# Alternating the PSUM bank of the Q transposes between bank 3 and the FFN's first up-projection bank

A Trainium2 kernel in raw Bass, reviewed for correctness before it was run.

## The reference

~~~python
import numpy as np
import jax
import jax.numpy as jnp
def _softmax(x, axis=-1):
    return jax.nn.softmax(x, axis=axis)
def _gelu(x):
    return jax.nn.gelu(x, approximate=True)
def _silu(x):
    return jax.nn.silu(x)
def _sigmoid(x):
    return jax.nn.sigmoid(x)
def _layernorm(x, axis=-1, eps=1e-05):
    m = jnp.mean(x, axis=axis, keepdims=True)
    v = jnp.var(x, axis=axis, keepdims=True)
    return (x - m) / jnp.sqrt(v + eps)
def _scatter_add(tgt, idx, src, axis=0):
    return tgt.at[idx].add(src)
def _segment_sum(src, seg, n):
    return jax.ops.segment_sum(src, seg, n)
kernel_name = 'mk_prb_d1_jaxref_r8_b76f73'
def setup_inputs(seed: int=0):
    np.random.seed(seed)
    _w = jnp.asarray
    def _L0_attn_setup():
        import jax, jax.numpy as jnp
        import numpy as np
        D_MODEL = 128
        D_STATE = 128
        EXPAND = 2
        HEADDIM = 64
        NGROUPS = 1
        D_INNER = EXPAND * D_MODEL
        NHEADS = D_INNER // HEADDIM
        N_ANGLES = D_STATE // 2 // 2
        CHUNK = 64
        DT_MIN, DT_MAX, DT_FLOOR, A_FLOOR = (0.001, 0.1, 0.0001, 0.0001)
        EPS = 1e-05
        BATCH, SEQLEN = (2, 256)
        def _rope(t, theta):
            na = theta.shape[-1]
            x1, x2, rest = (t[..., :na], t[..., na:2 * na], t[..., 2 * na:])
            c, s = (jnp.cos(theta), jnp.sin(theta))
            return jnp.concatenate([x1 * c - x2 * s, x1 * s + x2 * c, rest], axis=-1)
        def _rmsnorm(t, w):
            var = jnp.mean(t * t, axis=-1, keepdims=True)
            return t * jax.lax.rsqrt(var + EPS) * w
        def _forward(u, W_in, W_out, dt_bias, B_bias, C_bias, B_norm_w, C_norm_w, D):
            b, L, _ = u.shape
            proj = u @ W_in
            sizes = [D_INNER, D_INNER, D_STATE * NGROUPS, D_STATE * NGROUPS, NHEADS, NHEADS, NHEADS, N_ANGLES]
            z, x, Bg, Cg, dd_dt, dd_A, trap, angles = jnp.split(proj, np.cumsum(sizes)[:-1], axis=-1)
            z = z.reshape(b, L, NHEADS, HEADDIM)
            x = x.reshape(b, L, NHEADS, HEADDIM)
            a = jnp.minimum(-jax.nn.softplus(dd_A), -A_FLOOR)
            dt = jax.nn.softplus(dd_dt + dt_bias)
            adt = a * dt
            theta = jnp.cumsum(angles[:, :, None, :] * dt[..., None], axis=1)
            Bn = _rmsnorm(Bg, B_norm_w)
            Cn = _rmsnorm(Cg, C_norm_w)
            K = _rope(Bn[:, :, None, :] + B_bias, theta)
            Q = _rope(Cn[:, :, None, :] + C_bias, theta)
            beta = jax.nn.sigmoid(trap)
            g1 = beta * dt
            dt_prev = jnp.pad(dt[:, :-1], ((0, 0), (1, 0), (0, 0)))
            g2 = (1.0 - beta) * jnp.exp(adt) * dt_prev
            Kp = jnp.pad(K[:, :-1], ((0, 0), (1, 0), (0, 0), (0, 0)))
            xp = jnp.pad(x[:, :-1], ((0, 0), (1, 0), (0, 0), (0, 0)))
            nc = L // CHUNK
            ch = lambda t: t.reshape(b, nc, CHUNK, *t.shape[2:])
            Qc, Kc, Kpc, xc, xpc = (ch(Q), ch(K), ch(Kp), ch(x), ch(xp))
            g1c, g2c, adtc = (ch(g1), ch(g2), ch(adt))
            ell = jnp.cumsum(adtc, axis=2)
            decay = jnp.exp(ell[:, :, :, None, :] - ell[:, :, None, :, :])
            mask = jnp.tril(jnp.ones((CHUNK, CHUNK), bool))
            decay = jnp.where(mask[None, None, :, :, None], decay, 0.0)
            S1 = jnp.einsum('bcihn,bcjhn->bcijh', Qc, Kc) * g1c[:, :, None, :, :] * decay
            S2 = jnp.einsum('bcihn,bcjhn->bcijh', Qc, Kpc) * g2c[:, :, None, :, :] * decay
            y_intra = jnp.einsum('bcijh,bcjhp->bcihp', S1, xc) + jnp.einsum('bcijh,bcjhp->bcihp', S2, xpc)
            dec_end = jnp.exp(ell[:, :, -1:, :] - ell)
            Wsum = jnp.einsum('bcjh,bcjhp,bcjhn->bchpn', g1c * dec_end, xc, Kc) + jnp.einsum('bcjh,bcjhp,bcjhn->bchpn', g2c * dec_end, xpc, Kpc)
            chunk_decay = jnp.exp(ell[:, :, -1, :])
            def step(Hprev, inp):
                wc, cd = inp
                return (cd[:, :, None, None] * Hprev + wc, Hprev)
            H0 = jnp.zeros((b, NHEADS, HEADDIM, D_STATE), u.dtype)
            _, Hprevs = jax.lax.scan(step, H0, (jnp.moveaxis(Wsum, 1, 0), jnp.moveaxis(chunk_decay, 1, 0)))
            Hprevs = jnp.moveaxis(Hprevs, 0, 1)
            y_inter = jnp.einsum('bcihn,bcih,bchpn->bcihp', Qc, jnp.exp(ell), Hprevs)
            y = (y_intra + y_inter).reshape(b, L, NHEADS, HEADDIM)
            y = y + D[None, None, :, None] * x
            y = y * jax.nn.silu(z)
            return y.reshape(b, L, D_INNER) @ W_out
        key = jax.random.key(seed)
        ks = jax.random.split(key, 4)
        d_in_proj = 2 * D_INNER + 2 * D_STATE * NGROUPS + 3 * NHEADS + N_ANGLES
        u = jax.random.normal(ks[0], (BATCH, SEQLEN, D_MODEL), jnp.float32)
        W_in = jax.random.normal(ks[1], (D_MODEL, d_in_proj), jnp.float32) * 0.02
        W_out = jax.random.normal(ks[2], (D_INNER, D_MODEL), jnp.float32) * 0.02
        _dt = jnp.exp(jax.random.uniform(ks[3], (NHEADS,), jnp.float32) * (np.log(DT_MAX) - np.log(DT_MIN)) + np.log(DT_MIN))
        _dt = jnp.maximum(_dt, DT_FLOOR)
        dt_bias = _dt + jnp.log(-jnp.expm1(-_dt))
        return dict(u=u, W_in=W_in, W_out=W_out, dt_bias=dt_bias, B_bias=jnp.ones((NHEADS, D_STATE), jnp.float32), C_bias=jnp.ones((NHEADS, D_STATE), jnp.float32), B_norm_w=jnp.ones((D_STATE,), jnp.float32), C_norm_w=jnp.ones((D_STATE,), jnp.float32), D=jnp.ones((NHEADS,), jnp.float32))
    _L0_attn_in = _L0_attn_setup()
    def _L0_ffn_setup():
        import jax, jax.numpy as jnp
        import numpy as np
        B, N, D, F, E, K = (4, 256, 128, 512, 16, 2)
        EPS = 1e-05
        key = jax.random.key(seed)
        ks = jax.random.split(key, 6)
        scaled = lambda k, shape, fan: jax.random.normal(k, shape, jnp.float32) / np.float32(np.sqrt(fan))
        return {'x': jax.random.normal(ks[0], (B, N, D), jnp.float32), 'Wr': scaled(ks[1], (D, E), D), 'br': jnp.zeros((E,), jnp.float32), 'W1': scaled(ks[2], (E, D, F), D), 'W3': scaled(ks[3], (E, D, F), D), 'W2': scaled(ks[4], (E, F, D), F), 'gamma': jnp.ones((E, D), jnp.float32), 'beta': jnp.zeros((E, D), jnp.float32)}
    _L0_ffn_in = _L0_ffn_setup()
    _d = {'L0_attn_u': _L0_attn_in['u'], 'L0_attn_W_in': _L0_attn_in['W_in'], 'L0_attn_W_out': _L0_attn_in['W_out'], 'L0_attn_dt_bias': _L0_attn_in['dt_bias'], 'L0_attn_B_bias': _L0_attn_in['B_bias'], 'L0_attn_C_bias': _L0_attn_in['C_bias'], 'L0_attn_B_norm_w': _L0_attn_in['B_norm_w'], 'L0_attn_C_norm_w': _L0_attn_in['C_norm_w'], 'L0_attn_D': _L0_attn_in['D'], 'L0_ffn_Wr': _L0_ffn_in['Wr'], 'L0_ffn_br': _L0_ffn_in['br'], 'L0_ffn_W1': _L0_ffn_in['W1'], 'L0_ffn_W3': _L0_ffn_in['W3'], 'L0_ffn_W2': _L0_ffn_in['W2'], 'L0_ffn_gamma': _L0_ffn_in['gamma'], 'L0_ffn_beta': _L0_ffn_in['beta']}
    _x0 = _d['L0_attn_u']
    _d['L0_attn_u'] = jax.random.normal(jax.random.fold_in(jax.random.key(seed), 1), (4, 512, 128), dtype=_x0.dtype)
    del _x0
    return _d
def reference(L0_attn_u, L0_attn_W_in, L0_attn_W_out, L0_attn_dt_bias, L0_attn_B_bias, L0_attn_C_bias, L0_attn_B_norm_w, L0_attn_C_norm_w, L0_attn_D, L0_ffn_Wr, L0_ffn_br, L0_ffn_W1, L0_ffn_W3, L0_ffn_W2, L0_ffn_gamma, L0_ffn_beta):
    def _L0_attn_ref(u, W_in, W_out, dt_bias, B_bias, C_bias, B_norm_w, C_norm_w, D):
        import jax, jax.numpy as jnp
        import numpy as np
        D_MODEL = 128
        D_STATE = 128
        EXPAND = 2
        HEADDIM = 64
        NGROUPS = 1
        D_INNER = EXPAND * D_MODEL
        NHEADS = D_INNER // HEADDIM
        N_ANGLES = D_STATE // 2 // 2
        CHUNK = 64
        DT_MIN, DT_MAX, DT_FLOOR, A_FLOOR = (0.001, 0.1, 0.0001, 0.0001)
        EPS = 1e-05
        BATCH, SEQLEN = (2, 256)
        def _rope(t, theta):
            na = theta.shape[-1]
            x1, x2, rest = (t[..., :na], t[..., na:2 * na], t[..., 2 * na:])
            c, s = (jnp.cos(theta), jnp.sin(theta))
            return jnp.concatenate([x1 * c - x2 * s, x1 * s + x2 * c, rest], axis=-1)
        def _rmsnorm(t, w):
            var = jnp.mean(t * t, axis=-1, keepdims=True)
            return t * jax.lax.rsqrt(var + EPS) * w
        def _forward(u, W_in, W_out, dt_bias, B_bias, C_bias, B_norm_w, C_norm_w, D):
            b, L, _ = u.shape
            proj = u @ W_in
            sizes = [D_INNER, D_INNER, D_STATE * NGROUPS, D_STATE * NGROUPS, NHEADS, NHEADS, NHEADS, N_ANGLES]
            z, x, Bg, Cg, dd_dt, dd_A, trap, angles = jnp.split(proj, np.cumsum(sizes)[:-1], axis=-1)
            z = z.reshape(b, L, NHEADS, HEADDIM)
            x = x.reshape(b, L, NHEADS, HEADDIM)
            a = jnp.minimum(-jax.nn.softplus(dd_A), -A_FLOOR)
            dt = jax.nn.softplus(dd_dt + dt_bias)
            adt = a * dt
            theta = jnp.cumsum(angles[:, :, None, :] * dt[..., None], axis=1)
            Bn = _rmsnorm(Bg, B_norm_w)
            Cn = _rmsnorm(Cg, C_norm_w)
            K = _rope(Bn[:, :, None, :] + B_bias, theta)
            Q = _rope(Cn[:, :, None, :] + C_bias, theta)
            beta = jax.nn.sigmoid(trap)
            g1 = beta * dt
            dt_prev = jnp.pad(dt[:, :-1], ((0, 0), (1, 0), (0, 0)))
            g2 = (1.0 - beta) * jnp.exp(adt) * dt_prev
            Kp = jnp.pad(K[:, :-1], ((0, 0), (1, 0), (0, 0), (0, 0)))
            xp = jnp.pad(x[:, :-1], ((0, 0), (1, 0), (0, 0), (0, 0)))
            nc = L // CHUNK
            ch = lambda t: t.reshape(b, nc, CHUNK, *t.shape[2:])
            Qc, Kc, Kpc, xc, xpc = (ch(Q), ch(K), ch(Kp), ch(x), ch(xp))
            g1c, g2c, adtc = (ch(g1), ch(g2), ch(adt))
            ell = jnp.cumsum(adtc, axis=2)
            decay = jnp.exp(ell[:, :, :, None, :] - ell[:, :, None, :, :])
            mask = jnp.tril(jnp.ones((CHUNK, CHUNK), bool))
            decay = jnp.where(mask[None, None, :, :, None], decay, 0.0)
            S1 = jnp.einsum('bcihn,bcjhn->bcijh', Qc, Kc) * g1c[:, :, None, :, :] * decay
            S2 = jnp.einsum('bcihn,bcjhn->bcijh', Qc, Kpc) * g2c[:, :, None, :, :] * decay
            y_intra = jnp.einsum('bcijh,bcjhp->bcihp', S1, xc) + jnp.einsum('bcijh,bcjhp->bcihp', S2, xpc)
            dec_end = jnp.exp(ell[:, :, -1:, :] - ell)
            Wsum = jnp.einsum('bcjh,bcjhp,bcjhn->bchpn', g1c * dec_end, xc, Kc) + jnp.einsum('bcjh,bcjhp,bcjhn->bchpn', g2c * dec_end, xpc, Kpc)
            chunk_decay = jnp.exp(ell[:, :, -1, :])
            def step(Hprev, inp):
                wc, cd = inp
                return (cd[:, :, None, None] * Hprev + wc, Hprev)
            H0 = jnp.zeros((b, NHEADS, HEADDIM, D_STATE), u.dtype)
            _, Hprevs = jax.lax.scan(step, H0, (jnp.moveaxis(Wsum, 1, 0), jnp.moveaxis(chunk_decay, 1, 0)))
            Hprevs = jnp.moveaxis(Hprevs, 0, 1)
            y_inter = jnp.einsum('bcihn,bcih,bchpn->bcihp', Qc, jnp.exp(ell), Hprevs)
            y = (y_intra + y_inter).reshape(b, L, NHEADS, HEADDIM)
            y = y + D[None, None, :, None] * x
            y = y * jax.nn.silu(z)
            return y.reshape(b, L, D_INNER) @ W_out
        return _forward(u, W_in, W_out, dt_bias, B_bias, C_bias, B_norm_w, C_norm_w, D)
    def _L0_ffn_ref(x, Wr, br, W1, W3, W2, gamma, beta):
        import jax, jax.numpy as jnp
        import numpy as np
        B, N, D, F, E, K = (4, 256, 128, 512, 16, 2)
        EPS = 1e-05
        b, n, d = x.shape
        e = Wr.shape[1]
        xf = x.reshape(-1, d)
        logits = xf @ Wr + br
        probs = jax.nn.softmax(logits, axis=-1)
        vals, idx = jax.lax.top_k(probs, K)
        w = vals / vals.sum(axis=-1, keepdims=True)
        combine = jnp.zeros((xf.shape[0], e), x.dtype)
        for k in range(K):
            combine = combine + w[:, k:k + 1] * jax.nn.one_hot(idx[:, k], e, dtype=x.dtype)
        out = jnp.zeros_like(xf)
        for ei in range(e):
            h = jax.nn.silu(xf @ W1[ei]) * (xf @ W3[ei])
            y = h @ W2[ei]
            mu = y.mean(axis=-1, keepdims=True)
            var = ((y - mu) ** 2).mean(axis=-1, keepdims=True)
            y = (y - mu) * jax.lax.rsqrt(var + EPS) * gamma[ei] + beta[ei]
            out = out + combine[:, ei:ei + 1] * y
        return out.reshape(b, n, d)
    x = L0_attn_u
    xn = _layernorm(x, axis=-1)
    x = x + _L0_attn_ref(xn, L0_attn_W_in, L0_attn_W_out, L0_attn_dt_bias, L0_attn_B_bias, L0_attn_C_bias, L0_attn_B_norm_w, L0_attn_C_norm_w, L0_attn_D) + _L0_ffn_ref(xn, L0_ffn_Wr, L0_ffn_br, L0_ffn_W1, L0_ffn_W3, L0_ffn_W2, L0_ffn_gamma, L0_ffn_beta)
    return x
_drawn_inputs = setup_inputs
def setup_inputs(seed=0):
    import zlib
    import numpy as np
    out = dict(_drawn_inputs(seed))
    spreads = {'L0_attn_B_bias': (1.0, 0.6),
     'L0_attn_C_bias': (1.0, 0.6),
     'L0_attn_B_norm_w': (1.0, 0.6),
     'L0_attn_C_norm_w': (1.0, 0.6),
     'L0_attn_D': (1.0, 0.6),
     'L0_ffn_br': (0.0, 0.1),
     'L0_ffn_gamma': (1.0, 0.2),
     'L0_ffn_beta': (0.0, 0.1)}
    factors = {}
    for name, (base, spread) in spreads.items():
        noise = np.random.default_rng([zlib.crc32(name.encode()), seed]).standard_normal(out[name].shape)
        drawn = base * np.exp(spread * noise) if base else spread * noise
        out[name] = jnp.asarray(drawn.astype(out[name].dtype))
    for name, factor in factors.items():
        out[name] = (out[name] * factor).astype(out[name].dtype)
    return out
~~~

## The kernel before

This version passed the check below.

Parts that the change does not touch are left out, as marked.

~~~python
import concourse.bass as bass
from concourse import mybir
from contextlib import ExitStack
def build(nc, A_u, A_Win, A_Wout, A_dtb, A_Bb, A_Cb, A_Bw, A_Cw, A_D, A_Wr, A_br, A_W1, A_W3, A_W2,
          A_gamma, A_beta, A_out):
    fp32, bf16, fp16, i32 = mybir.dt.float32, mybir.dt.bfloat16, mybir.dt.float16, mybir.dt.int32
    ALU = mybir.AluOpType
    ACT = mybir.ActivationFunctionType
    X = mybir.AxisListType.X
    P = 128
    NBATCH, SEQ, DM = A_u.shape
    NT = NBATCH * SEQ // P
    TB = SEQ // P
    T = NT * P
    NH, DS = A_Bb.shape
    DI = A_Wout.shape[0]
    HD = DI // NH
    NA = (A_Win.shape[1] - 2 * DI - 2 * DS - 3 * NH)
    NE, _, F = A_W1.shape
    FC = F // P
    TOPK = 2
    NQ = TOPK * NT
    ZX, BC = 2 * DI, 2 * DS
    NARROW = 3 * NH + NA + NE
    WIDE = ZX + BC
    H = P // 2
    HALVES = (TOPK * T - NE) // H + NE
    NFULL = TOPK * T // P
    NMIX = NE // 2
    assert HALVES - 2 * NFULL <= 2 * NMIX
    NB = NFULL + NMIX
    NU = NFULL + 2 * NMIX
    DUMP = 1 + TOPK * T
    NRES = DUMP + NB * P
    SETS = 4
    HALF = 3
    SLOTS = 2 * HALF
    FIVE, MIXED = 5, 2
    assert T <= 2048 and NA == 32
    assert NB == FIVE * NMIX and 2 * NB == FIVE * NT
    PRE = 8480
    RESTS = 7
    WARM = 6
    WARM_ROUTING = 3
    ARMS = (4, 5, 7)
    THETA = (4, 5, 7, 3)
    ARMS_READ = (7, 8, 6, 0)
    CUT = (0, 1, 3, 2)
    Z_BANKS = (6, 7, 2, 3, 4, 5, 6, 7)
    EPS = 1e-5
    A_FLOOR = 1e-4
    SUMMED = 8
    ROWS = ((8, 10), (10, 12), (12, 14), (14, 16))
    MAGIC = 1.5 * 2.0 ** 23
    INV_2PI = 0.15915494309189535
    TWO_PI = 6.2831845
    HALF_PI = 1.5707963267948966
    TINY = 1e-37
    NEG = -1e30
    xn_dram = nc.dram_tensor("xn_dram", [T, DM], fp32, kind="Internal").ap()
    l_dram = nc.dram_tensor("l_dram", [NT, NH * P], fp32, kind="Internal").ap()
    e_dram = nc.dram_tensor("e_dram", [NT, NH * P], fp32, kind="Internal").ap()
    res_dram = nc.dram_tensor("res_dram", [NRES, DM], fp32, kind="Internal").ap()
    ctx = ExitStack()
    with ctx:
        def sb(name, shape, dt=fp32):
            return ctx.enter_context(nc.sbuf_tensor(name, shape, dt))
        def sem(name):
            return ctx.enter_context(nc.semaphore(name))
        def sems(name, n):
            return [sem(f"{name}{j}") for j in range(n)]
        bank = [ctx.enter_context(nc.psum_tensor(f"bank{i}", [P, 512], fp32)) for i in range(8)]
        w_up = sb("w_up", [P, SETS, 2, F])
# ... lines 74 to 82 left out
        dskip = sb("dskip", [P, NH])
        ident = sb("ident", [P, P])
        iota_e = sb("iota_e", [P, NE])
        mhalf = sb("mhalf", [P, NT])
# ... lines 87 to 101 left out
        rms = sb("rms", [P, 2])
        kq = sb("kq", [P, 2, NH, DS])
        ang = sb("ang", [P, NH * NA])
        trig = sb("trig", [P, 2, NH, NA])
        rot = sb("rot", [P, 4, 2, NH, NA])
        flat_rot = rot[:, :, :, :, :].rearrange("p r q h n -> p (r q h n)")
        kqT = sb("kqT", [P, 2, NH * P])
        sd = sb("sd", [P, NH, P])
        bn_kq = sd[:, 0:2, :]
# ... lines 111 to 138 left out
        def scratch(shape, dt=fp32):
# ... lines 140 to 142 left out
            flat = pre[:, :]
            words = n if dt not in (bf16, fp16) else (n + 1) // 2
            v = flat[:, used[0]:used[0] + words]
            used[0] += words
# ... lines 147 to 150 left out
            if len(shape) == 4:
                v = v.rearrange("p (a b c) -> p a b c", b=shape[2], c=shape[3])
            return v
        low = scratch([P, P])
        ones = scratch([P, P])
# ... lines 156 to 218 left out
        both_h = scratch([P, NT, NE], bf16)
        lane_h = (kqT[:, :, :].rearrange("p q c -> p (q c)").bitcast(fp16).rearrange("p (t l) -> p t l", l=P),
                  flat_rot.bitcast(fp16).rearrange("p (t l) -> p t l", l=P))
        row_h = blk[:, :, :].rearrange("p s d -> p (s d)")[:, 0:NQ * NB // 2].bitcast(fp16)\
            .rearrange("p (q b) -> p q b", b=NB)
        cut_ = [kq[:, q, :, :].rearrange("p h n -> p (h n)") for q in range(2)]
        assert used[0] <= PRE, used[0]
        x_in = sems("x_in", NBATCH)
        win_in, small_in, rest_in, xn_out, l_out = (sem(n) for n in (
            "win_in", "small_in", "rest_in", "xn_out", "l_out"))
        e_out = sem("e_out")
        l_in, e_in = sems("l_in", len(ROWS)), sems("e_in", 2)
        consts_set, later_set, pool_step, dve_step, act_step = (sem(n) for n in (
            "consts_set", "later_set", "pool_step", "dve_step", "act_step"))
        var_ready, rstd_ready, xnA_ready, xnV_ready, xnT_psum, xnT_ready, nar_psum, nar_ready = (sem(n) for n in (
            "var_ready", "rstd_ready", "xnA_ready", "xnV_ready", "xnT_psum", "xnT_ready", "nar_psum", "nar_ready"))
        spt_ready, spe_ready, spu_ready, spl_ready, spr_ready, bete_ready, bet1_ready = (sem(n) for n in (
            "spt_ready", "spe_ready", "spu_ready", "spl_ready", "spr_ready", "bete_ready", "bet1_ready"))
        adt_ready, L_psum, L_exp, L_copied, lrow_ready, erow_ready, bet_ready, betn_psum, omb_ready, turns_ready, theta_psum, theta_ready = (
            sem(n) for n in ("adt_ready", "L_psum", "L_exp", "L_copied", "lrow_ready", "erow_ready", "bet_ready", "betn_psum", "omb_ready",
                             "turns_ready", "theta_psum", "theta_ready"))
        top_in, top_out, both_ready, pos_psum, hot_ready, perm_psum, expert_ready, expert_psum, dtp_ready = (sem(n) for n in (
            "top_in", "top_out", "both_ready", "pos_psum", "hot_ready", "perm_psum", "expert_ready", "expert_psum",
            "dtp_ready"))
        pos_used, gidx_ready, sidx_ready, blk_e_ready = (sem(n) for n in (
            "pos_used", "gidx_ready", "sidx_ready", "blk_e_ready"))
        z_psum, z_ready, turns_cut, lg_read, tot_psum = (sem(n) for n in (
            "z_psum", "z_ready", "turns_cut", "lg_read", "tot_psum"))
        g_ready, lng_ready, wstate_ready, lnw_ready, rows_cut, arm_psum, decay_ready, own_ready, decay_done = (
            sem(n) for n in ("g_ready", "lng_ready", "wstate_ready", "lnw_ready", "rows_cut", "arm_psum", "decay_ready", "own_ready",
                             "decay_done"))
        names = ("x_psum bc_psum sq_done ms_ready rms_ready k0_ready q0_ready ang_ready"
                 " trig_ready xd_ready rot_dve rot_pool k_rot kT_psum qT_psum kT_ready qT_ready"
                 " score_psum sd_ready x_ready xs_ready gate_ready qs_ready inter_psum intra_psum state_psum bcw_ready"
                 " state_dec state_ready y_ready out_psum acc_done")
        s = {n: sem(n) for n in names.split()}
        fnames = ("blkT_psum blkT_ready h1_psum h3_psum gl_ready hm_ready y_psum"
                  " st_ready mv_ready ve_ready rstd_ready yc_ready res_ready turned_psum turned")
        f = {n: sem("f_" + n) for n in fnames.split()}
        blk_in, gam_in, res_out = sems("f_blk_in", SLOTS), sems("f_gam_in", SLOTS), sems("f_res_out", SLOTS)
        up_in, w2_in = sems("f_up_in", SETS), sems("f_w2_in", SETS)
        res_in = sems("res_in", 4)
        second_ready, fin_ready, fin_step, out_done = (sem(n) for n in (
            "second_ready", "fin_ready", "fin_step", "out_done"))
        PARTS = (0, 4, 9, 13, NT)
        BY_ACT = (0, 1)
        block = ctx.enter_context(nc.Block())
        def bc(ap, n, k):
            v = ap.unsqueeze(k + 1)
            shape = list(v.shape)
            shape[k + 1] = n
            return v.to_broadcast(shape)
        def nth(b, of):
            return b // of + 1
        def exists(b):
            return 0 <= b < NB
        def mixed(b):
            return 0 <= b < NB and b % FIVE == MIXED
        def mixes(b):
            return max(0, (b + FIVE - 1 - MIXED) // FIVE)
        def entry(b):
            return NFULL + mixes(b) if mixed(b) else b - mixes(b)
        def sets(b):
            u = b + mixes(b)
            return (u, u + 1) if mixed(b) else (u,)
        def user(u):
            return [b for b in range(NB) if u in sets(b)][0]
        def expert(u):
            b = user(u)
            return NFULL + 2 * mixes(b) + u - sets(b)[0] if mixed(b) else entry(b)
        def gammas(b):
            return sum(64 if mixed(c) else 32 for c in range(b % SLOTS, b + 1, SLOTS))
        def again(eng, sem_, v):
            if v > 0:
                eng.wait_ge(sem_, v)
        def blocks_of(t):
            b0 = FIVE * (t // 2) + 2 * (t % 2)
            return list(range(b0, b0 + 2 + t % 2))
        def weave(iteration):
            for t in range(NT + 1):
                iteration(t, t < NT, t > 0, (blocks_of(t) + [None])[0:3])
        def wait_xn(eng, t):
            b = t // TB
            if b in BY_ACT:
                eng.wait_ge(xnA_ready, BY_ACT.index(b) * TB + t % TB + 1)
            else:
                eng.wait_ge(xnV_ready, (b - len(BY_ACT)) * TB + t % TB + 1)
        @block.sync
        def _(sp_):
            x_v = A_u.rearrange("b (j p) d -> p (b j) d", p=P)
            for b in range(NBATCH):
                sp_.dma_start(acc[:, b * TB:(b + 1) * TB, :], x_v[:, b * TB:(b + 1) * TB, :])\
# ... lines 311 to 329 left out
            def load(u):
# ... lines 331 to 338 left out
                again(sp_, f["res_ready"], b - SLOTS + 1)
                lo, hi = (part * H, (part + 1) * H) if mixed(b) else (0, P)
                for v, w in ((gam, A_gamma), (shift_y, A_beta)):
                    sp_.dma_start(v[lo:hi, b % SLOTS, :], w[bass.ds(e, 1), :].to_broadcast([hi - lo, DM]))\
# ... lines 343 to 362 left out
            for t in range(NT):
                for b in blocks_of(t):
                    if t >= 2 and b == blocks_of(t)[0]:
                        load_row(t)
                    for u in sets(b):
# ... lines 368 to 386 left out
        def _(pool):
            g = nc.gpsimd
            n = [0]
            def link(ins):
                n[0] += 1
                ins.then_inc(pool_step, 1)
                pool.wait_ge(pool_step, n[0])
            for m, v in ((ident, 0.0), (ones, 1.0), (tri, 1.0), (low, 1.0), (shift, 0.0), (wrap, 0.0),
                         (mhalf, -0.5), (ident_h, 0.0), (ones_h, 1.0), (tri_h, 1.0), (half_pi, HALF_PI)):
                last = g.memset(m[:, :], v)
            g.memset(neg_h[:, :, :], 0.0)
            link(g.iota(iota_e[:, :], [[1, NE]], base=0, channel_multiplier=0, allow_small_or_imprecise_dtypes=True))
            for m, cmp, fill, b0, cm, step in (
                    (ident, ALU.not_equal, 1.0, 0, 1, -1), (ident_h, ALU.not_equal, 1.0, 0, 1, -1),
                    (tri, ALU.is_ge, 0.0, 0, -1, 1), (tri_h, ALU.is_ge, 0.0, 0, -1, 1),
                    (low, ALU.is_gt, 0.0, 0, 1, -1), (shift, ALU.not_equal, 1.0, -1, 1, -1),
# ... lines 403 to 407 left out
            for b in range(NBATCH):
                c = slice(b * TB, (b + 1) * TB)
                pool.wait_ge(var_ready, b + 1)
                if b in BY_ACT:
                    link(g.tensor_tensor(rx[:, c], vx[:, c], mhalf[:, c], ALU.pow))
                    g.tensor_tensor(nmr[:, c], negm[:, c], rx[:, c], ALU.mult).then_inc(rstd_ready, 1)
                else:
                    g.tensor_tensor(rx[:, c], vx[:, c], mhalf[:, c], ALU.pow).then_inc(rstd_ready, 1)
            g.iota(at_full, [[0, 1]], base=0, channel_multiplier=1, allow_small_or_imprecise_dtypes=True)
# ... lines 417 to 478 left out
            def gather(b):
                if not exists(b):
                    return
                again(pool, f["blkT_psum"], b - SLOTS + 1)
                g.indirect_dma_start(out=blk[:, b % SLOTS, :], out_offset=None, in_=xn_dram,
# ... lines 484 to 494 left out
            def rot_sine(t):
# ... lines 496 to 499 left out
                sn = bc(trig[:, 0, :, :], 2, 0)
                x1, x2 = kq[:, :, :, 0:NA], kq[:, :, :, NA:2 * NA]
                g.tensor_tensor(rot[:, 1], x2, sn, ALU.mult).then_inc(s["rot_pool"], 1)
                g.tensor_tensor(rot[:, 3], x1, sn, ALU.mult).then_inc(s["rot_pool"], 1)
# ... lines 504 to 512 left out
            def weigh_q(t):
                pool.wait_ge(s["qT_ready"], t + 1)
                pool.wait_ge(e_in[t % 2], 16 * (t // 2 + 1))
                again(pool, s["inter_psum"], t)
                g.tensor_tensor(qs[:, :], kqT[:, 1, :], e_row[:, t % 2, :], ALU.mult).then_inc(s["qs_ready"], 1)
            def finish(b):
                if not exists(b):
                    return
                pool.wait_ge(f["ve_ready"], b + 1)
                again(pool, f["res_ready"], b)
                g.tensor_tensor(rstd[:, :], mv[:, 1:2], mhalf[:, 0:1], ALU.pow).then_inc(f["rstd_ready"], 1)
            def store(b):
                if not exists(b):
                    return
                pool.wait_ge(f["res_ready"], b + 1)
                g.indirect_dma_start(out=res_dram, in_=res[:, b % HALF, :], in_offset=None,
# ... lines 529 to 554 left out
            weave(iteration)
        @block.tensor
        def _(pe):
            m = nc.tensor.matmul
            pe.wait_ge(consts_set, 8)
            for _ in range(WARM):
                m(bank[7][:, :], ones_h[:, :], neg_h[:, :, :].rearrange("p h i -> p (h i)"), start=True, stop=True)
            per = NT // 2
            for b in range(NBATCH + 1):
                if b < NBATCH:
                    for j in range(TB):
                        t = b * TB + j
                        wait_xn(pe, t)
                        nc.tensor.transpose(bank[b][:, j * P:(j + 1) * P], xrow[:, t, :], ident[:, :])\
                            .then_inc(xnT_psum, 1)
                        if b < 2:
# ... lines 571 to 595 left out
            W = NT * NH
# ... lines 597 to 626 left out
                v = turns[:, b * TB:(b + 1) * TB, :].rearrange("p j c -> p (j c)")
                m(bank[THETA[b]][:, :], tri, v, start=True, stop=False)
                for d in range(1, TB):
                    last = m(bank[THETA[b]][:, d * P:], ones, v[:, 0:(TB - d) * P], start=False, stop=(d == TB - 1))
                last.then_inc(theta_psum, 1)
            def invert(k):
                pe.wait_ge(hot_ready, k + 1)
                for t in range(NT):
                    q = k * NT + t
                    last = m(bank[6][:, 0:NB], lane_h[k][:, t, :], row_h[:, q, :], start=(q == 0), stop=(q == NQ - 1))
                if k == TOPK - 1:
                    last.then_inc(perm_psum, 1)
            def project_x(t):
                again(pe, s["x_ready"], t)
                again(pe, s["xs_ready"], t)
                again(pe, s["xd_ready"], t)
                m(bank[0][:, 0:DI], xnT[:, t * P:(t + 1) * P], w_in[:, DI:2 * DI], start=True, stop=True)\
                    .then_inc(s["x_psum"], 1)
            def project_bc(t):
                again(pe, s["state_ready"], t - 1)
                m(bank[1][:, 0:BC], xnT[:, t * P:(t + 1) * P], w_in[:, ZX:WIDE], start=True, stop=True)\
                    .then_inc(s["bc_psum"], 1)
            for t in range(SUMMED):
                sum_decays(t)
            sum_turns(0)
            pe.wait_ge(pos_used, 1)
            project_x(0)
            project_bc(0)
            invert(0)
            pe.wait_ge(expert_ready, 1)
            pe.wait_ge(omb_ready, 1)
            nc.tensor.transpose(bank[3][0:1, 0:NU], full_n[0:NU], ident[0:NU, 0:NU]).then_inc(expert_psum, 1)
            sum_turns(1)
            sum_turns(2)
            invert(1)
            sum_turns(3)
            def turn_kq(t):
                pe.wait_ge(s["k_rot"], 2 * (t + 1))
                if t == 0:
                    pe.wait_ge(lrow_ready, 1)
                    pe.wait_ge(theta_ready, CUT.index(3) + 1)
                again(pe, s["sd_ready"], t)
                for h in range(NH):
                    last = nc.tensor.transpose(bank[2][:, h * P:(h + 1) * P], kq[:, 0, h, :], ident[:, :])
                last.then_inc(s["kT_psum"], 1)
                again(pe, s["y_ready"], t)
                for h in range(NH):
                    last = nc.tensor.transpose(bank[3][:, h * P:(h + 1) * P], kq[:, 1, h, :], ident[:, :])
                last.then_inc(s["qT_psum"], 1)
            def state_product(t):
                pe.wait_ge(s["xs_ready"], t + 1)
                again(pe, s["state_ready"], t)
                for h in range(NH):
                    last = m(bank[1][:, DI + h * HD:DI + (h + 1) * HD], kq[:, 0, h, :], xs_w[:, h, :],
                             start=True, stop=True)
                last.then_inc(s["state_psum"], 1)
            def scores(u):
                pe.wait_ge(s["kT_ready"], u + 1)
                pe.wait_ge(s["qT_ready"], u + 1)
                for h in range(NH):
                    last = m(bank[2][:, h * P:(h + 1) * P], kqT[:, 0, h * P:(h + 1) * P],
                             kqT[:, 1, h * P:(h + 1) * P], start=True, stop=True)
                last.then_inc(s["score_psum"], 1)
            def inter(u):
                again(pe, s["acc_done"], u)
                pe.wait_ge(s["xd_ready"], u + 1)
                for c in range(2):
                    m(bank[3][:, c * P:(c + 1) * P], x_d[:, u % 2, 2 * c:2 * c + 2, :].rearrange("p h d -> p (h d)"),
                      ident[:, :], is_transpose=True, start=(c == 0), stop=False)
                again(pe, s["state_ready"], u)
                pe.wait_ge(s["qs_ready"], u + 1)
                for h in range(NH):
                    lo, c = h % 2 * HD, h // 2 * P
                    last = m(bank[3][lo:lo + HD, c:c + P], state[:, h, :], qs[:, h * P:(h + 1) * P],
                             start=False, stop=False)
                last.then_inc(s["inter_psum"], 1)
            def intra(u):
                pe.wait_ge(s["sd_ready"], u + 1)
                pe.wait_ge(s["x_ready"], u + 1)
                for h in range(NH):
                    lo, c = h % 2 * HD, h // 2 * P
                    last = m(bank[3][lo:lo + HD, c:c + P], x_w[:, u % 2, h, :], sd[:, h, :], start=False,
                             stop=(h >= NH - 2))
                last.then_inc(s["intra_psum"], 1)
            def project_out(u):
                pe.wait_ge(s["y_ready"], u + 1)
                if u + 1 < NT:
                    pe.wait_ge(s["qT_ready"], u + 2)
                for c in range(2):
                    last = m(bank[3][:, 0:DM], yT[:, c * P:(c + 1) * P], w_out[:, c, :], start=(c == 0), stop=(c == 1))
                last.then_inc(s["out_psum"], 1)
            def turn_block(b):
                if exists(b):
                    pe.wait_ge(blk_in[b % SLOTS], 16 * nth(b, SLOTS))
                    again(pe, f["blkT_ready"], b)
                    again(pe, f["turned"], mixes(b - 2))
                    nc.tensor.transpose(bank[6][:, 0:P], blk[:, b % SLOTS, :], ident[:, :])\
                        .then_inc(f["blkT_psum"], 1)
            def up(b, n, out, done):
                if mixed(b):
                    for c in range(2):
                        lo, hi = c * F // 2, (c + 1) * F // 2
                        for k, u in enumerate(sets(b)):
                            last = m(bank[out][k * H:(k + 1) * H, lo:hi], blkT[:, b % 2, k * H:(k + 1) * H],
                                     w_up[:, u % SETS, n, lo:hi], start=True, stop=True)
                else:
                    u = sets(b)[0]
                    for c in range(FC):
                        last = m(bank[out][:, c * P:(c + 1) * P], w_up[:, u % SETS, n, c * P:(c + 1) * P],
                                 blkT[:, b % 2, :], start=True, stop=True)
                last.then_inc(f[done], 1)
            def rise(b):
                if exists(b):
                    pe.wait_ge(f["blkT_ready"], b + 1)
                    for u in sets(b):
                        pe.wait_ge(up_in[u % SETS], 32 * nth(u, SETS))
                    again(pe, f["gl_ready"], b)
                    up(b, 0, 4, "h1_psum")
                    again(pe, f["hm_ready"], b)
                    up(b, 1, 5, "h3_psum")
            def turn_h(b):
                if mixed(b):
                    pe.wait_ge(f["hm_ready"], b + 1)
                    pe.wait_ge(f["blkT_ready"], min(b + 3, NB))
                    for c in range(FC):
                        last = nc.tensor.transpose(bank[6][:, c * P:(c + 1) * P], hm[:, b % 2, c * P:(c + 1) * P],
                                                   ident[:, :])
                    last.then_inc(f["turned_psum"], 1)
            def down(b):
                if not exists(b):
                    return
                pe.wait_ge(f["hm_ready"], b + 1)
                for u in sets(b):
                    pe.wait_ge(w2_in[u % SETS], 16 * nth(u, SETS))
                again(pe, f["yc_ready"], b)
                if b == 0:
                    pe.wait_ge(theta_ready, NBATCH)
                if mixed(b):
                    pe.wait_ge(f["turned"], mixes(b) + 1)
                for c in range(FC):
                    if mixed(b):
                        for k, u in enumerate(sets(b)):
                            last = m(bank[7][k * H:(k + 1) * H, 0:DM], hT[:, c * P + k * H:c * P + (k + 1) * H],
                                     w2[:, u % SETS, c, :], start=(c == 0), stop=(c == FC - 1))
                    else:
                        u = sets(b)[0]
                        last = m(bank[7][:, 0:DM], hm[:, b % 2, c * P:(c + 1) * P], w2[:, u % SETS, c, :],
                                 start=(c == 0), stop=(c == FC - 1))
                last.then_inc(f["y_psum"], 1)
            def iteration(t, first, second, blocks):
                b0, b1, b2 = blocks
                begins, ends_ = t == 0, t == NT
                if begins:
                    pe.wait_ge(sidx_ready, 1)
                    turn_block(b0)
                    pe.wait_ge(theta_ready, 2)
                    rise(b0)
                    turn_block(b0 + 1)
                    turn_kq(t)
                    turn_block(b0 + 2)
                elif first:
                    project_x(t)
                if ends_:
# ... lines 790 to 823 left out
        def _(act):
            a = nc.scalar.activation
            nc.scalar.preload_act_table_set("natural_log_exp_and_others")
            for b in range(NBATCH):
# ... lines 828 to 833 left out
                if b:
                    act.wait_ge(xnT_psum, TB * b)
                    a(xnT[:, (b - 1) * SEQ:b * SEQ], bank[b - 1][:, :], ACT.Copy).then_inc(xnT_ready, 1)
            act.wait_ge(xnT_psum, TB * NBATCH)
            a(xnT[:, (NBATCH - 1) * SEQ:], bank[NBATCH - 1][:, :], ACT.Copy).then_inc(xnT_ready, 1)
            per = NT // 2
            for q in range(2):
                act.wait_ge(lg_read, q + 1)
                a(nar[:, q * per:(q + 1) * per, :].rearrange("p t c -> p (t c)"), bank[4 + q][:, 0:per * NARROW],
                  ACT.Copy).then_inc(nar_ready, 1)
            act.wait_ge(nar_ready, 2)
            a(bet_e, nar[:, :, 2 * NH:3 * NH], ACT.Exp, scale=-1.0).then_inc(bete_ready, 1)
# ... lines 846 to 853 left out
            for q in range(2 * NBATCH):
                act.wait_ge(z_psum, q + 1)
                b, c = q // 2, q % 2
                a(gate[:, c, b * SEQ:(b + 1) * SEQ], bank[Z_BANKS[q]][:, :], ACT.Copy).then_inc(z_ready, 1)
            act.wait_ge(top_in, 1)
            a(e2, m2, ACT.Exp).then_inc(top_out, 1)
            act.wait_ge(betn_psum, 1)
            a(omb.rearrange("p t h -> p (t h)"), bank[3][:, 0:NT * NH], ACT.Identity, bias=1.0, scale=-1.0)\
                .then_inc(omb_ready, 1)
            act.wait_ge(L_psum, 1)
            a(eL[:, :, :, :].rearrange("p a t h -> p (a t h)"), bank[2][:, 0:3 * NT * NH], ACT.Exp)\
                .then_inc(L_exp, 1)
            a(L_s.rearrange("p t h -> p (t h)"), bank[2][:, 0:NT * NH], ACT.Copy).then_inc(L_copied, 1)
            a(lrow[0:NT * NH, :], bank[2][0:NT * NH, 3 * NT * NH:3 * NT * NH + P], ACT.Copy).then_inc(lrow_ready, 1)
            act.wait_ge(g_ready, 1)
            a(lnG, gmax, ACT.Ln).then_inc(lng_ready, 1)
            act.wait_ge(lrow_ready, 1)
            a(erow[0:NT * NH, :], lrow[0:NT * NH, :], ACT.Exp).then_inc(erow_ready, 1)
            first_trig = trig[:, 0, :, :].rearrange("p h n -> p (h n)")
            def squares(t):
                act.wait_ge(s["bc_psum"], t + 1)
                again(act, s["k_rot"], 2 * t)
                for n in range(2):
                    a((ang[:, :], first_trig)[n] if t == 0 else flat_rot[:, n * DS:(n + 1) * DS], bank[1][:, n * DS:(n + 1) * DS], ACT.Square,
                      accum_out=ms[:, n:n + 1]).then_inc(s["sq_done"], 1)
            act.wait_ge(lnw_ready, 1)
            for t in range(NT):
                if t == SUMMED + 4:
                    squares(0)
                if t >= SUMMED:
                    act.wait_ge(rows_cut, t + 1 - SUMMED)
                else:
                    act.wait_ge(arm_psum, t + 1)
                for h in range(NH):
                    d_h = decay[:, t, h * P:(h + 1) * P]
                    last = a(d_h, d_h if t >= SUMMED else bank[ARMS[t % 3]][:, h * P:(h + 1) * P], ACT.Exp,
                             bias=lnw[:, t, h:h + 1])
                last.then_inc(decay_ready, 1)
            def sines(t):
                act.wait_ge(theta_ready, (1, 2, NBATCH, NBATCH)[t // TB])
                act.wait_ge(s["sq_done"], 2 * (t + 1) if t == 0 else 2 * t)
                a(ang[:, :], theta[:, t, :], ACT.Abs).then_inc(s["ang_ready"], 1)
                again(act, s["k_rot"], 2 * t)
                again(act, s["rot_pool"], 2 * t)
                a(trig[:, 0, :, :].rearrange("p h n -> p (h n)"), theta[:, t, :], ACT.Sin, scale=TWO_PI)
                act.wait_ge(s["ang_ready"], t + 1)
                a(trig[:, 1, :, :].rearrange("p h n -> p (h n)"), ang[:, :], ACT.Sin, scale=-TWO_PI,
                  bias=half_pi[:, 0:1]).then_inc(s["trig_ready"], 1)
            def out_kq(t):
                act.wait_ge(s["kT_psum"], t + 1)
                a(kqT[:, 0, :], bank[2][:, :], ACT.Copy).then_inc(s["kT_ready"], 1)
                act.wait_ge(s["qT_psum"], t + 1)
                a(kqT[:, 1, :], bank[3][:, :], ACT.Copy).then_inc(s["qT_ready"], 1)
            def weigh(t):
                act.wait_ge(s["x_psum"], t + 1)
                if t == 0:
                    act.wait_ge(wstate_ready, 1)
                again(act, s["state_psum"], t)
                for h in range(NH):
                    last = a(xs_w[:, h, :], bank[0][:, h * HD:(h + 1) * HD], ACT.Copy,
                             scale=wstate[:, t, h:h + 1])
                last.then_inc(s["xs_ready"], 1)
            def gates(t):
                tile = gate[:, :, t * P:(t + 1) * P]
                a(tile, tile, ACT.Silu).then_inc(s["gate_ready"], 1)
                again(act, s["inter_psum"], t - 1)
                for h in range(NH):
                    last = a(x_d[:, t % 2, h, :], bank[0][:, h * HD:(h + 1) * HD], ACT.Copy, scale=dskip[:, h:h + 1])
                last.then_inc(s["xd_ready"], 1)
                again(act, s["intra_psum"], t - 1)
                a(x_w[:, t % 2, :, :].rearrange("p h d -> p (h d)"), bank[0][:, 0:DI], ACT.Copy)\
                    .then_inc(s["x_ready"], 1)
            def out_block(b):
                if exists(b):
                    act.wait_ge(f["blkT_psum"], b + 1)
                    again(act, f["h3_psum"], b - 1)
                    a(blkT[:, b % 2, :], bank[6][:, 0:P], ACT.Copy).then_inc(f["blkT_ready"], 1)
            def silu(b):
                if exists(b):
                    act.wait_ge(f["h1_psum"], b + 1)
                    again(act, f["hm_ready"], b)
                    a(gl, bank[4][:, :], ACT.Silu).then_inc(f["gl_ready"], 1)
            def out_h(b):
                if mixed(b):
                    act.wait_ge(f["turned_psum"], mixes(b) + 1)
                    again(act, f["y_psum"], b - FIVE + 1)
                    a(hT[:, :], bank[6][:, :], ACT.Copy).then_inc(f["turned"], 1)
            def iteration(t, first, second, blocks):
                b0, b1, b2 = blocks
                begins = t == 0
                if begins:
                    nc.scalar.preload_act_table_set("silu_and_others")
                    act.wait_ge(rest_in, 16 * RESTS)
                if first:
                    sines(t)
                if begins:
                    weigh(t)
                    gates(t)
# ... lines 952 to 972 left out
            def weigh_results(q):
                act.wait_ge(res_in[q], 16 * TOPK)
                for t in range(PARTS[q], PARTS[q + 1]):
                    second = decay[:, :, :].rearrange("p t c -> p (t c)")[:, T + t * DM:T + (t + 1) * DM]
                    last = a(second, second, ACT.Copy, scale=wtop[:, 1, t:t + 1])
                last.then_inc(second_ready, 1)
            for q in range(4):
                weigh_results(q)
        @block.vector
        def _(dve):
# ... lines 983 to 991 left out
            def of(b):
                return slice(b * TB, (b + 1) * TB)
            def moments(b):
                dve.wait_ge(x_in[b], 16)
# ... lines 996 to 1100 left out
            def cut_turns(b):
                sums, done = bank[THETA[b]], CUT.index(b)
                dve.wait_ge(theta_psum, b + 1)
                cut = turns[:, b * TB:(b + 1) * TB, :].rearrange("p j c -> p (j c)") if b >= 2 else cut_[b]
                ts(cut, sums[:, :], MAGIC, -MAGIC, ALU.add, ALU.add).then_inc(turns_cut, 1)
                dve.wait_ge(turns_cut, done + 1)
# ... lines 1107 to 1117 left out
            def norm_kq(t):
# ... lines 1119 to 1123 left out
                for q, done in enumerate(("k0_ready", "q0_ready")):
                    stt(kq[:, q], bc(bn_kq[:, q, :], NH, 0), rms[:, q:q + 1], bias_kq[:, q], ALU.mult, ALU.add)\
                        .then_inc(s[done], 1)
            def weigh_bc(t):
# ... lines 1128 to 1131 left out
            def rot_cosine(t):
# ... lines 1133 to 1135 left out
                cs = bc(trig[:, 1, :, :], 2, 0)
                x1, x2 = kq[:, :, :, 0:NA], kq[:, :, :, NA:2 * NA]
                tt(rot[:, 0], x1, cs, ALU.mult).then_inc(s["rot_dve"], 1)
                tt(rot[:, 2], x2, cs, ALU.mult).then_inc(s["rot_dve"], 1)
            def rotate(t):
                dve.wait_ge(s["rot_dve"], 2 * (t + 1))
                dve.wait_ge(s["rot_pool"], 2 * (t + 1))
                x1, x2 = kq[:, :, :, 0:NA], kq[:, :, :, NA:2 * NA]
                tt(x1, rot[:, 0], rot[:, 1], ALU.subtract).then_inc(s["k_rot"], 1)
                tt(x2, rot[:, 2], rot[:, 3], ALU.add).then_inc(s["k_rot"], 1)
# ... lines 1146 to 1163 left out
            def gate_y(u):
# ... lines 1165 to 1167 left out
                tt(yT[:, :].rearrange("p (c i) -> p c i", i=P), bank[3][:, 0:DI].rearrange("p (c i) -> p c i", i=P),
                   gate[:, :, u * P:(u + 1) * P], ALU.mult).then_inc(s["y_ready"], 1)
            def add_out(u):
                dve.wait_ge(s["out_psum"], u + 1)
                tt(acc[:, u, :], acc[:, u, :], bank[3][:, 0:DM], ALU.add).then_inc(s["acc_done"], 1)
            def product(b):
                if not exists(b):
                    return
                dve.wait_ge(f["h3_psum"], b + 1)
                dve.wait_ge(f["gl_ready"], b + 1)
                again(dve, f["y_psum"], b - 1)
                tt(hm[:, b % 2, :], gl, bank[5][:, :], ALU.mult).then_inc(f["hm_ready"], 1)
            def norm_y(b):
                if not exists(b):
                    return
                dve.wait_ge(f["y_psum"], b + 1)
                v.bn_stats(st6[:, :], bank[7][:, 0:DM]).then_inc(f["st_ready"], 1)
# ... lines 1185 to 1193 left out
            def shift_block(b):
                if not exists(b):
                    return
                old = b - HALF
                dve.wait_ge(f["rstd_ready"], b + 1)
# ... lines 1199 to 1277 left out
_INS = ['L0_attn_u', 'L0_attn_W_in', 'L0_attn_W_out', 'L0_attn_dt_bias', 'L0_attn_B_bias', 'L0_attn_C_bias',
        'L0_attn_B_norm_w', 'L0_attn_C_norm_w', 'L0_attn_D', 'L0_ffn_Wr', 'L0_ffn_br', 'L0_ffn_W1', 'L0_ffn_W3',
        'L0_ffn_W2', 'L0_ffn_gamma', 'L0_ffn_beta']
def kernel(**inputs):
# ... lines 1282 to 1287 left out
    for name in _INS:
        a = _np.ascontiguousarray(inputs[name])
        arrays[f"in_{name}_dram"] = a
        args.append(nc.dram_tensor(f"in_{name}_dram", a.shape, _mybir.dt.from_np(a.dtype), kind="ExternalInput").ap())
    u = inputs['L0_attn_u']
    out = nc.dram_tensor("out_0_dram", tuple(u.shape), _mybir.dt.float32, kind="ExternalOutput").ap()
    build(nc, *args, out)
    r = _run(nc, [arrays], core_ids=[0])
    return r.results[0]["out_0_dram"]
~~~

## The change

The attention path crowds bank 3: the Q transposes, the inter/intra accumulation and the output projection of neighbouring tiles all queue for it. The change sends the Q transposes of even tiles to bank 4, in the gap after a block's first up-projection has been read by the SiLU and before the next block's is written. For those tiles the transposes no longer wait for `gate_y`, and `project_out` no longer waits for the Q copy. New waits on `gl_ready` and `qT_ready` guard the borrowed bank; odd tiles keep bank 3.

~~~diff
--- before.py
+++ after.py
@@ -261,8 +261,10 @@
         second_ready, fin_ready, fin_step, out_done = (sem(n) for n in (
             "second_ready", "fin_ready", "fin_step", "out_done"))
         PARTS = (0, 4, 9, 13, NT)
         BY_ACT = (0, 1)
+        def q_bank(t):
+            return bank[4] if t % 2 == 0 else bank[3]
         block = ctx.enter_context(nc.Block())
         def bc(ap, n, k):
             v = ap.unsqueeze(k + 1)
             shape = list(v.shape)
@@ -668,11 +670,14 @@
                 again(pe, s["sd_ready"], t)
                 for h in range(NH):
                     last = nc.tensor.transpose(bank[2][:, h * P:(h + 1) * P], kq[:, 0, h, :], ident[:, :])
                 last.then_inc(s["kT_psum"], 1)
-                again(pe, s["y_ready"], t)
+                if t % 2 == 0:
+                    pe.wait_ge(f["gl_ready"], blocks_of(t)[1] + 1 if t > 0 else 1)
+                else:
+                    pe.wait_ge(s["y_ready"], t)
                 for h in range(NH):
-                    last = nc.tensor.transpose(bank[3][:, h * P:(h + 1) * P], kq[:, 1, h, :], ident[:, :])
+                    last = nc.tensor.transpose(q_bank(t)[:, h * P:(h + 1) * P], kq[:, 1, h, :], ident[:, :])
                 last.then_inc(s["qT_psum"], 1)
             def state_product(t):
                 pe.wait_ge(s["xs_ready"], t + 1)
                 again(pe, s["state_ready"], t)
@@ -709,9 +714,9 @@
                              stop=(h >= NH - 2))
                 last.then_inc(s["intra_psum"], 1)
             def project_out(u):
                 pe.wait_ge(s["y_ready"], u + 1)
-                if u + 1 < NT:
+                if u % 2 == 0:
                     pe.wait_ge(s["qT_ready"], u + 2)
                 for c in range(2):
                     last = m(bank[3][:, 0:DM], yT[:, c * P:(c + 1) * P], w_out[:, c, :], start=(c == 0), stop=(c == 1))
                 last.then_inc(s["out_psum"], 1)
@@ -740,8 +745,10 @@
                     pe.wait_ge(f["blkT_ready"], b + 1)
                     for u in sets(b):
                         pe.wait_ge(up_in[u % SETS], 32 * nth(u, SETS))
                     again(pe, f["gl_ready"], b)
+                    if mixed(b):
+                        pe.wait_ge(s["qT_ready"], 2 * mixes(b) + 1)
                     up(b, 0, 4, "h1_psum")
                     again(pe, f["hm_ready"], b)
                     up(b, 1, 5, "h3_psum")
             def turn_h(b):
@@ -902,9 +909,9 @@
             def out_kq(t):
                 act.wait_ge(s["kT_psum"], t + 1)
                 a(kqT[:, 0, :], bank[2][:, :], ACT.Copy).then_inc(s["kT_ready"], 1)
                 act.wait_ge(s["qT_psum"], t + 1)
-                a(kqT[:, 1, :], bank[3][:, :], ACT.Copy).then_inc(s["qT_ready"], 1)
+                a(kqT[:, 1, :], q_bank(t)[:, :], ACT.Copy).then_inc(s["qT_ready"], 1)
             def weigh(t):
                 act.wait_ge(s["x_psum"], t + 1)
                 if t == 0:
                     act.wait_ge(wstate_ready, 1)
~~~

## The check

The check is the build for the chip, then a run in the instruction-level simulator with its race detector on. The run must end, and the outputs must be finite and agree with the reference within bounds. The ways it can end:

A. it passes
B. a data race: two accesses to the same memory (SBUF, PSUM or DRAM) that nothing orders, a PSUM bank conflict among them
C. a semaphore race: a wait that different increments can meet, or an increment or clear that is not ordered with a wait and can change what the wait sees
D. deadlock or hang: instructions wait on each other for ever, whether the build finds the cycle, the simulator stops, or the run times out
E. NaN or inf turns up in an output or on the way
F. wrong values: finite, but they differ from the reference by more than the check allows
G. a read of memory that was never written or still holds another tile's data, or an access out of bounds
H. the build refuses the kernel: no space, an operand or instruction that the hardware rules do not allow, or a check of the builder such as low-precision accumulation
I. the chip stops the program with an error

## The review, before the run

Numbers used: NT = 16, NB = 40. Even t = 2k has blocks 5k and 5k+1. Odd t has 5k+2 (mixed), 5k+3 and 5k+4. The call order inside the PE and ACT iterations is mostly not shown, so some orders are inferred from waits that the earlier version must satisfy.

**Bank 4, even t > 0.** Writers are `up(b, 0, 4, "h1_psum")` and the Q transposes. Readers are `a(gl, bank[4][:, :], ACT.Silu)` and `out_kq`; both readers run on ACT.
- Before the transposes, PE waits `gl_ready >= blocks_of(t)[1] + 1` = 5k+2, so the SiLU of block 5k+1 has read the bank.
- The next writer should be `rise(5k+2)`. `mixes(5k+2)` = (5k+4)//5 = k, so it waits `qT_ready >= 2k+1` = t+1, the copy of this tile. The count is right.
- This needs `rise(5k+1)`, `turn_kq(2k)`, `rise(5k+2)` in that PE order, and `silu(5k+1)`, `out_kq(2k)`, `silu(5k+2)` on ACT. Any other order deadlocks. The constants look chosen to fit, but the calls are not visible.

**Bank 4, t = 0.** This is the place that deserves the least trust.
- The prologue issues `rise(b0)`, `turn_block(b0 + 1)`, `turn_kq(t)`, `turn_block(b0 + 2)`. The transposes wait `gl_ready >= 1`, so `silu(0)` must precede `out_kq(0)` on ACT, or PE and ACT block each other.
- The next bank-4 writer is `rise(1)`, not `rise(2)`. Block 1 is not mixed, so the new `if mixed(b):` wait does not apply.
- `rise(1)` waits `blkT_ready >= 2`, its `up_in`, and `gl_ready >= 1`. The last was already met before the Q transposes.
- Only `blkT_ready >= 2` could cover the copy, and only if ACT runs `out_block(1)` after `out_kq(0)`. PE turns block 1 before `turn_kq(0)`, so the mirrored ACT order is `out_block(1)` first.
- `scores(0)` waits `qT_ready >= 1`, but the u-indexed stages appear to belong to iteration 1.
- `turn_block(3)` waits `blkT_ready >= 3` and would help only if issued before `rise(1)`, with `out_block(2)` after `out_kq(0)`.
- If none of these holds, PE writes h1 of block 1 into bank 4 while ACT copies K from bank 2 and then Q from bank 4. That is an unordered write against a read in one bank. The Trainium skill's PSUM page calls a TensorE write against a ScalarE read in one bank and quadrant a collision. The wait in `rise(2)` comes one block too late.

**Bank 3.**
- Odd t keeps `y_ready >= t`, so `gate_y(t-1)` has read the bank.
- `project_out(u)` with even u waits `qT_ready >= u+2`; at u = 14 that is 16, which is reached. With odd u, Q of u+1 is in bank 4, so no wait is needed; u = 15 is safe.
- `inter(u)` waits `acc_done >= u`. For odd u, the preceding `project_out(u-1)` also orders the Q copy. Safe.

**kqT reuse on even t.** Dropping `y_ready` does not expose `kqT[:, 1]`. The old wait forces `inter(t-1)` and `intra(t-1)` ahead of `turn_kq(t)` on PE, and `inter` already waits `qs_ready`, so Pool's read precedes `qT_psum`. `scores(t-1)` precedes in PE order.

**Earlier tenants of bank 4.** The turns sum for b = 0 is cut before `theta_ready` reaches 2, which PE awaits before `rise(b0)`. Safe.

**Written-bits and shapes.** Q fills all 512 columns of one fp32 bank, as before. Later h1 matmuls use `start=True`, so no partial sum crosses the borrowing. Numerics, dtypes and operand shapes are unchanged, and no allocation is added.

**Semaphores.** No increments were added. `gl_ready` and `qT_ready` still have only ACT as producer, and every wait is a monotone threshold.

The steady state closes on paper. The first trip leaves `rise(1)` against `out_kq(0)` unclosed by any visible line.

Chances: A 0.38, B 0.42, C 0.01, D 0.13, E 0.01, F 0.03, G 0.01, H 0.005, I 0.005.

Forecast: B.

## The result

The version failed with a data race.

~~~text
PsumBankConflict: PSUM bank conflict (core 0): Activation READ(bank4) and the earlier PE WRITE(bank4) both use PSUM bank 4, partitions 0-31, and nothing orders them: the earlier instruction is PE instruction #209 and engine Activation is only synchronized with PE instructions through #204. Two engines may not access one 2048-byte PSUM bank within the same 32-partition quadrant at the same time, reads included and whether or not their bytes overlap (here partitions 0-127 on PE and 0-127 on Activation): the bank is one single-ported RAM per partition and the hardware does not arbitrate. On trn2 the NEFF runs to completion and NRT reports TRAINIUM_NC_ERROR_TYPE_PSUM_COLLISION (NRT_EXEC_COMPLETED_WITH_ERR, code 1004), a colliding read can return corrupted data and a colliding Activation or DVE write is mostly dropped; measured for every pairing of a PE write, an Activation read or write and a DVE read or write in one block, clean across quadrants and across banks. Order the two with a semaphore wait, or put them on different banks. (neuron-cc's scheduler fences such pairs, in a pass concourse does not run; Tile serializes the accesses to each PSUM bank.)
Prior Instruction I-2429 :  PE Matmult out=[dt.float32@bank4_set+384:[[512, 128], [1, 128]]] in=[dt.float32@blkT_set+128:[[256, 128], [1, 128]], dt.float32@w_up_set+1408:[[4096, 128], [1, 128]]] start_tensor_calc=True stop_tensor_calc=True tile_size=(128, 128) tile_position=(0, 0)  update:S[f_h1_psum]++1
Current Instruction I-4362 : ACT Activation wait:S[qT_psum]>=1 out=[dt.float32@kqT_set+512:[[1024, 128], [1, 512]]] in=[dt.float32@bank4_set:[[512, 128], [1, 512]], 0, 1, 0] func=ActivationFunctionType.Copy  update:S[qT_ready]++1
~~~

## The repair

A later version passed the same check. Against the failing version:

~~~diff
--- before.py
+++ after.py
@@ -257,19 +257,19 @@
         f = {n: sem("f_" + n) for n in fnames.split()}
         blk_in, gam_in, res_out = sems("f_blk_in", SLOTS), sems("f_gam_in", SLOTS), sems("f_res_out", SLOTS)
         up_in, w2_in = sems("f_up_in", SETS), sems("f_w2_in", SETS)
         res_in = sems("res_in", 4)
         second_ready, fin_ready, fin_step, out_done = (sem(n) for n in (
             "second_ready", "fin_ready", "fin_step", "out_done"))
         PARTS = (0, 4, 9, 13, NT)
         BY_ACT = (0, 1)
         def q_bank(t):
-            return bank[4] if t % 2 == 0 else bank[3]
+            return bank[4] if t > 0 and t % 2 == 0 else bank[3]
         block = ctx.enter_context(nc.Block())
         def bc(ap, n, k):
             v = ap.unsqueeze(k + 1)
             shape = list(v.shape)
             shape[k + 1] = n
             return v.to_broadcast(shape)
         def nth(b, of):
             return b // of + 1
         def exists(b):
@@ -665,22 +665,22 @@
             def turn_kq(t):
                 pe.wait_ge(s["k_rot"], 2 * (t + 1))
                 if t == 0:
                     pe.wait_ge(lrow_ready, 1)
                     pe.wait_ge(theta_ready, CUT.index(3) + 1)
                 again(pe, s["sd_ready"], t)
                 for h in range(NH):
                     last = nc.tensor.transpose(bank[2][:, h * P:(h + 1) * P], kq[:, 0, h, :], ident[:, :])
                 last.then_inc(s["kT_psum"], 1)
-                if t % 2 == 0:
-                    pe.wait_ge(f["gl_ready"], blocks_of(t)[1] + 1 if t > 0 else 1)
+                if t > 0 and t % 2 == 0:
+                    pe.wait_ge(f["gl_ready"], blocks_of(t)[1] + 1)
                 else:
-                    pe.wait_ge(s["y_ready"], t)
+                    again(pe, s["y_ready"], t)
                 for h in range(NH):
                     last = nc.tensor.transpose(q_bank(t)[:, h * P:(h + 1) * P], kq[:, 1, h, :], ident[:, :])
                 last.then_inc(s["qT_psum"], 1)
             def state_product(t):
                 pe.wait_ge(s["xs_ready"], t + 1)
                 again(pe, s["state_ready"], t)
                 for h in range(NH):
                     last = m(bank[1][:, DI + h * HD:DI + (h + 1) * HD], kq[:, 0, h, :], xs_w[:, h, :],
                              start=True, stop=True)
@@ -741,19 +741,19 @@
                                  blkT[:, b % 2, :], start=True, stop=True)
                 last.then_inc(f[done], 1)
             def rise(b):
                 if exists(b):
                     pe.wait_ge(f["blkT_ready"], b + 1)
                     for u in sets(b):
                         pe.wait_ge(up_in[u % SETS], 32 * nth(u, SETS))
                     again(pe, f["gl_ready"], b)
                     if mixed(b):
-                        pe.wait_ge(s["qT_ready"], 2 * mixes(b) + 1)
+                        again(pe, s["qT_ready"], 2 * mixes(b) + 1)
                     up(b, 0, 4, "h1_psum")
                     again(pe, f["hm_ready"], b)
                     up(b, 1, 5, "h3_psum")
             def turn_h(b):
                 if mixed(b):
                     pe.wait_ge(f["hm_ready"], b + 1)
                     pe.wait_ge(f["blkT_ready"], min(b + 3, NB))
                     for c in range(FC):
                         last = nc.tensor.transpose(bank[6][:, c * P:(c + 1) * P], hm[:, b % 2, c * P:(c + 1) * P],
~~~

## Which parts matter

Each of these was run through the same check:

- only the part of the repair at lines 266 to 266 (from `return bank[4] if t % 2 == 0 else bank[3]`) of the failing version: passed the check
- only the part of the repair at lines 674 to 677 (from `if t % 2 == 0:`) of the failing version: failed with a data race ("PsumBankConflict: PSUM bank conflict (core 0): PE WRITE(bank4) and the earlier Activation READ(bank4) both use PSUM bank 4, partitions 0-31, and nothing orders them: the earlier instruction is Activation instruction #115 and engine PE is only synchronized with Activation instructions through #114. Two engines may not access one 2048-byte PSUM bank within the same 32-partition quadrant at the same time, reads included and whether or not their bytes overlap (here partitions 0-127 on Activation and 0-127 on PE): the bank is one single-ported RAM per partiti")
- only the part of the repair at lines 750 to 750 (from `pe.wait_ge(s["qT_ready"], 2 * mixes(b) + 1)`) of the failing version: failed with a data race, as before

## Why

The fault is in the first trip. The new Q transposes of tile 0 go to bank 4, and the next writer of bank 4 does not wait for the copy that empties it.

Three places make it up. `return bank[4] if t % 2 == 0 else bank[3]` includes t = 0. The new guard in `turn_kq` uses `gl_ready` 1 for t = 0, but `blocks_of(t)[1] + 1` for later even t. The guard in `rise` is under `if mixed(b):`.

For even t = 2k > 0 the constants form a closed window. The transposes wait for the SiLU of block 5k+1, and the next writer, block 5k+2, is mixed and waits `qT_ready` 2k+1.

At t = 0 the window opens one block earlier, after the SiLU of block 0. The prologue issues `rise(b0)`, `turn_block(b0 + 1)`, `turn_kq(t)`, so the next bank-4 writer is `rise(1)`. Block 1 is not mixed, since 1 % 5 is not 2, so it skips the new wait. Its `gl_ready` wait asks for 1, which was already met before the transposes. Block 2 has `mixes(2)` = 0 and does wait `qT_ready` 1, one block too late.

The message fits this. The ACT instruction waits `S[qT_psum]>=1`, so it is `out_kq(0)` reading Q from bank 4. The PE instruction updates `f_h1_psum` and reads `w_up_set+1408`, which is 1024 + 384: set 1, n = 0, c = 3. It also reads `blkT_set+128`, so b is odd. Block 1 has u = 1 and matches; its c = 3 matmul is the last that `up(1, 0, 4, "h1_psum")` issues.

That write had run before the read. PE had therefore passed `blkT_ready` 2, so `out_block(1)` comes before the Q copy in ACT's order. ACT's `qT_psum` wait reaches back only to the transposes (synchronized through #204), not forward to #209.

The part runs single out the cure. Changing only `q_bank`, so that tile 0 uses bank 3, passed. Tile 0's Q then no longer shares a bank with `rise(1)`, and bank 3 is where the earlier passing version put it. This removes the conflict rather than hiding it: the copy no longer touches bank 4 on that trip. The `gl_ready` 1 wait that remains at t = 0 in that run does no harm to the check.

Changing only the waits in `turn_kq` failed with another race: a PE write of bank 4 against an earlier ACT read. For t = 0 that edit drops the `gl_ready` 1 wait, because `again` with 0 emits nothing, while the transposes still go to bank 4. For every other t it emits the same wait. The exposed read is most likely `silu(0)`; the printed text is cut off before it names the instruction. Within the full repair this hunk only removes a wait that is no longer needed.

Changing `pe.wait_ge` to `again` in `rise` failed as before. The value `2 * mixes(b) + 1` is never below 1, so both spellings emit the same wait.

The altered condition in `project_out` and the steady-state windows for even t > 0 stayed in the passing part run, so they are not at fault.

A wait on `qT_ready` 1 in `rise(1)` would be another way to close the gap. It was not run. It would deadlock if ACT ran `silu(1)` before `out_kq(0)`, but the message speaks against that order: `silu(1)` waits `h1_psum` 2, which #209 raises, and ACT was synchronized only through #204. The exact PE instructions numbered 205 to 208 are also not settled.

## On a chip

Yes: the Trainium skill's PSUM page reports that a TensorE write and a ScalarE read of one bank and quadrant at once raise `PSUM_COLLISION` and that colliding reads mostly return wrong data. Even without overlap in time, the order seen here would copy block 1's h1 into `kqT` in place of tile 0's Q, since by the code the h1 matmuls overwrite all of bank 4; that outcome was not run.

## The review in hindsight

The review named the cause and chose B. The deciding step was to treat t = 0 apart from the steady state and ask who writes bank 4 next: "The next bank-4 writer is `rise(1)`, not `rise(2)`. Block 1 is not mixed, so the new `if mixed(b):` wait does not apply."

It then went through each remaining wait in `rise(1)` and found `gl_ready >= 1` already met and `blkT_ready >= 2` useful only if `out_block(1)` came after `out_kq(0)`. It inferred the opposite order from the prologue's `turn_block(b0 + 1)` before `turn_kq(t)`, and the message confirms that inference.

The steady-state count it closed on paper also held, as the run with only `q_bank` changed passed.

## What to carry to other kernels

When a change lends a PSUM bank to a second user, name for every trip both the last user before the loan and the first user after it, and check a wait on each side. Work the first trip out separately: here its entry guard used a different block number, so the exit guard sat on the wrong block. A guard under a condition such as `if mixed(b):` does not hold back a next writer that fails that condition, so check the condition on each trip.
